# A change to a kernel

A Trainium2 kernel in Tile. Each change is traced through the code before it is run; then its result is given, and at the end why.

## The inputs

The reference program's inputs, by name, type and shape:

~~~text
x: float32 [16, 64, 256]
ctx_768: float32 [16, 1024, 192]
L0_xattn_Wq: float32 [256, 256]
L0_xattn_bq: float32 [256]
L0_xattn_Wk: float32 [256, 192]
L0_xattn_bk: float32 [256]
L0_xattn_Wv: float32 [256, 192]
L0_xattn_bv: float32 [256]
L0_attn_w_qkv: float32 [256, 768]
L0_attn_ln_w: float32 [256]
L0_attn_w_proj: float32 [256, 256]
L0_ffn_gate_w: float32 [8, 256]
L0_ffn_w1: float32 [8, 256, 704]
L0_ffn_w2: float32 [8, 704, 256]
L0_ffn_w3: float32 [8, 256, 704]
L0_ffn_sw1: float32 [256, 384]
L0_ffn_sw2: float32 [384, 256]
L0_ffn_sw3: float32 [256, 384]
L1_xattn_Wq: float32 [256, 256]
L1_xattn_bq: float32 [256]
L1_xattn_Wkv: float32 [512, 192]
L1_xattn_bkv: float32 [512]
L1_xattn_Wo: float32 [256, 256]
L1_xattn_bo: float32 [256]
L1_attn_attention_mask: int32 [4, 512]
L1_attn_ln_attn_g: float32 [256]
L1_attn_ln_attn_b: float32 [256]
L1_attn_Wq: float32 [256, 256]
L1_attn_bq: float32 [256]
L1_attn_Wk: float32 [256, 256]
L1_attn_bk: float32 [256]
L1_attn_Wv: float32 [256, 256]
L1_attn_bv: float32 [256]
L1_attn_ln_conv_g: float32 [256]
L1_attn_ln_conv_b: float32 [256]
L1_attn_conv_w: float32 [256, 64, 4]
L1_attn_conv_b: float32 [256]
L1_attn_ln_boom_g: float32 [256]
L1_attn_ln_boom_b: float32 [256]
L1_attn_Wb: float32 [1024, 256]
L1_attn_bb: float32 [1024]
L1_attn_Wu: float32 [256, 1024]
L1_attn_bu: float32 [256]
L1_ffn_router_W: float32 [256, 8]
L1_ffn_router_b: float32 [8]
L1_ffn_W1: float32 [8, 256, 1024]
L1_ffn_b1: float32 [8, 1024]
L1_ffn_W2: float32 [8, 1024, 256]
L1_ffn_b2: float32 [8, 256]
L2_xattn_Wq: float32 [256, 512]
L2_xattn_Wk: float32 [192, 512]
L2_xattn_Wv: float32 [192, 512]
L2_xattn_Wo: float32 [512, 256]
L2_xattn_bo: float32 [256]
L2_attn_theta_log: float32 [128]
L2_attn_nu_log: float32 [128]
L2_attn_gamma_log: float32 [128]
L2_attn_B_re: float32 [128, 256]
L2_attn_B_im: float32 [128, 256]
L2_attn_C_re: float32 [256, 128]
L2_attn_C_im: float32 [256, 128]
L2_attn_D: float32 [256]
L2_ffn_Wg: float32 [256, 8]
L2_ffn_bg: float32 [8]
L2_ffn_W1: float32 [8, 256, 1024]
L2_ffn_W2: float32 [8, 256, 1024]
L2_ffn_W3: float32 [8, 1024, 256]
L3_xattn_Wq: float32 [256, 512]
L3_xattn_Wk: float32 [192, 512]
L3_xattn_Wv: float32 [192, 512]
L3_xattn_Wo: float32 [512, 256]
L3_xattn_bo: float32 [256]
L3_attn_in_proj_w: float32 [256, 1024]
L3_attn_conv_w: float32 [512, 1, 3]
L3_attn_conv_b: float32 [512]
L3_attn_x_proj_w: float32 [512, 544]
L3_attn_dt_proj_w: float32 [512, 512]
L3_attn_dt_proj_b: float32 [512]
L3_attn_out_proj_w: float32 [512, 256]
L3_attn_A_log: float32 [512, 16]
L3_attn_D_param: float32 [512]
L3_ffn_k0: bool [512, 1024]
L3_ffn_k1: bool [1024, 1024]
L3_ffn_k2: bool [1024, 256]
L3_ffn_s0: float32 []
L3_ffn_s1: float32 []
L3_ffn_s2: float32 []
~~~

## The kernel

This version passes the check below. Parts that the changes do not touch are left out, as marked.

~~~python
from contextlib import ExitStack, nullcontext
from types import SimpleNamespace
import numpy as np
import concourse.bass as bass
import concourse.tile as tile
from concourse import mybir
from concourse.masks import make_causal_mask, make_identity, make_upper_triangular
F32 = mybir.dt.float32
I32 = mybir.dt.int32
U8 = mybir.dt.uint8
AF = mybir.ActivationFunctionType
ALU = mybir.AluOpType
# ... lines 13 to 15 left out
T = B * S
NT = T // 128
KEYS, CD = 1024, 192
HC = CD // 2
NK = KEYS // 128
E = 8
# ... lines 22 to 34 left out
class Net:
    def __init__(self, tc, a):
# ... lines 37 to 42 left out
        self.routed = None
# ... lines 44 to 49 left out
    def mm(self, out, pairs):
        for n, (lhsT, rhs) in enumerate(pairs):
# ... lines 52 to 54 left out
    def warm(self, out, n):
        for _ in range(n):
# ... lines 57 to 68 left out
    def add_to_x(self, i, ps):
        self.nc.vector.tensor_tensor(
            self.xs[:, i, :], self.xs[:, i, :], ps, ALU.add
        )
    def col(self, name, n=0, rows=128):
        at = VEC_AT[name] + n
        return self.vecs[:rows, at : at + 1]
# ... lines 76 to 79 left out
    def pack(self, ahead=True):
# ... lines 81 to 83 left out
        if ahead:
# ... lines 85 to 89 left out
    def carve(self, rows, *shape):
        n = int(np.prod(shape))
        v = self.ring_tile[:rows, self.ring_at : self.ring_at + n]
# ... lines 93 to 96 left out
        elif len(shape) == 3:
# ... lines 98 to 127 left out
    def norm(self, src, eps, out, put):
        nc = self.nc
        for i in range(NT):
# ... lines 131 to 144 left out
    def norm_x(self):
        self.htok = self.act.tile([128, NT, D], F32, tag="htok", name="htok")
        self.hT = self.act.tile([128, 2, T], F32, tag="hT", name="hT")
        self.norm(
            self.xs, 1e-5, lambda i: self.htok[:, i, :],
            lambda i, ps: self.evict(self.hT[:, :, i * 128 : (i + 1) * 128], ps),
        )
    def more_ctx(self, pool):
        for _ in range(2):
# ... lines 154 to 157 left out
            self.ctxT.append(cT)
            self.ctx.append(ck)
# ... lines 160 to 210 left out
    def pack_L0_room(self):
        self.slot()
        rooms = []
        for _ in range(3):
# ... lines 215 to 220 left out
            rooms.append((qs, kT, self.carve(128, D), qk, p16, [p16T[:, j] for j in range(2)]))
        return rooms
    def L0_first(self):
        nc = self.nc
        wq, wk, wv = self.pack(ahead=False)
# ... lines 226 to 231 left out
        def fetch(i):
            got = [self.fetch_ctx(2 * i + par, tokens=False) for par in range(2)]
            for par, (_, ck) in enumerate(got):
                nc.sync.dma_start(ck, self.a["ctx"][2 * i + par])
            return got
        with self.tc.manual_schedule(engines={mybir.EngineType.PE}):
# ... lines 238 to 247 left out
            for half in range(2):
                cols = bass.ts(half, 512)
                for ch in range(2):
                    rows = HC + ch
                    ps = self.misc([rows, 512])
                    self.mm(ps, [(wk[:, o, ch * HC : ch * HC + rows], qT[:, o, cols]) for o in range(2)])
                    self.evict(qp[:rows, ch, cols], ps)
# ... lines 255 to 300 left out
            for n in range(NT + 2):
                got = (n, *scores(n)) if n < NT else None
# ... lines 303 to 327 left out
            while attn.go():
                next(shared, None)
            for _ in shared:
# ... lines 331 to 355 left out
    ):
# ... lines 357 to 367 left out
        def normalized(i):
            if i < 2:
                self.carry(i, self.lp.tile([128, 4, D], F32, tag="p", bufs=2, name="p"))
            else:
                self.carry(i, tag="o", bufs=1)
            mv, rs = self.norm_tile(self.xs[:, i, :], 1e-5)
            o = self.lp.tile([128, D], F32, tag="o", bufs=1, name="o")
            nc.vector.tensor_scalar(o, self.xs[:, i, :], mv[:, 0:1], rs, ALU.subtract, ALU.mult)
            nc.gpsimd.tensor_tensor(self.xs[:, i, :], self.xs[:, i, :], bo, ALU.add)
            hT[i] = self.lp.tile([128, 2, 128], F32, tag="hT", bufs=2, name="hT")
            self.evict(hT[i], self.transposed(o, 0 if i else warm))
        def queries(i):
            ps = large([128, 4, 128])
            for m in range(4):
                self.mm(
                    ps[:, m, :], [(wq[:, c, m * 128 : (m + 1) * 128], hT[i][:, c, :]) for c in range(2)],
                )
            qT = self.lp.tile([128, 4, 128], F32, tag="qT", bufs=1, name="qT")
            nc.vector.tensor_scalar(qT, ps, 64**-0.5, None, ALU.mult)
            qpT[i] = qT, [
                [self.lp.tile([128, 8, S], F32, tag=f"qp{n}", bufs=3, name=f"qp{n}") for _ in range(2)]
                for n in range(2)
            ]
        def with_keys(i, n):
            qT, qp = qpT[i]
            ps = [large([128, 4, 2, S]) for _ in range(2)]
            for hp in range(4):
                for r in range(2):
                    rows = slice(64 * r, 64 * r + 64)
                    self.mm(
                        ps[r][:, hp].rearrange("p b q -> p (b q)"),
                        [(wkT[rows, hp, 128 * n : 128 * n + 128], qT[rows, hp, :])],
# ... lines 400 to 405 left out
        def scores(i, par, g, sums, ctx, between):
            qp = qpT[i][1]
            sc = [self.lps.tile([128, KEYS], F32, tag="sc", bufs=2, name="sc") for _ in range(2)]
            for n in range(2):
                if n and between is not None:
                    with_keys(*between)
                for u in range(2):
                    h = 4 * g + 2 * u
                    for kh in range(2):
                        rows = slice(64 * kh, 64 * kh + 64) if n else slice(0, 128)
                        at = slice(KEYS, KEYS + 512) if n else bass.ts(kh, 512)
                        nc.tensor.matmul(
                            sc[u][:, bass.ts(kh, 512)],
                            qp[n][par][rows, h : h + 2, :].rearrange("p h q -> p (h q)"), ctx[0][rows, at],
# ... lines 420 to 455 left out
        def shares(sums):
# ... lines 457 to 459 left out
            for par in range(2):
                for r in range(2):
                    rows = slice(64 * r, 64 * r + 64)
                    self.mm(
                        pr[32 * r : 32 * r + 4, par, :], [(r8[rows, 4 * par : 4 * par + 4], self.ident[rows, rows])]
# ... lines 465 to 473 left out
        def values(onT):
            ps = [self.misc([128, 2, 128]) for _ in range(2)]
            for n in range(2):
                for hp in range(4):
                    for r in range(2):
                        rows = slice(64 * r, 64 * r + 64)
                        w, x = (
                            (wv0[:, 2 * hp + r, :], onT[0][:, 2 * hp + r]) if n else
                            (wv1[rows, hp, :], onT[1][rows, hp])
                        )
                        nc.tensor.matmul(
                            ps[hp // 2][rows, hp % 2, :], w, x.rearrange("p b q -> p (b q)"),
# ... lines 486 to 494 left out
        with self.tc.manual_schedule(engines={mybir.EngineType.PE}):
            first()
            normalized(0)
            queries(0)
# ... lines 499 to 501 left out
            steps = [(i, par, g) for i in range(NT) for par in range(2) for g in range(2)]
            one = tile = None
            for k in range(len(steps) + 2):
# ... lines 505 to 518 left out
                if one is not None:
                    pT = self.lp.tile([128, NK, 2, 128], F32, tag="pT", bufs=1, name="pT")
                    keys_first(one["p"][0], pT[:, :, 0, :])
# ... lines 522 to 524 left out
                if one is not None:
                    keys_first(one["p"][1], pT[:, :, 1, :])
# ... lines 527 to 529 left out
                if now is not None:
                    between = (i + 1, g) if par and i + 1 < NT else None
# ... lines 532 to 535 left out
                if one is not None:
                    averages(one["x"], pT, one["ctx"][1], one["onT"])
# ... lines 538 to 540 left out
                if one is not None and one["x"][1:] == (1, 1):
                    tile = one
                if now is not None and (par, g) == (0, 1):
                    if i + 2 < NT:
                        normalized(i + 2)
                    if i + 1 < NT:
                        queries(i + 1)
                one = now
# ... lines 549 to 564 left out
    def causal_attention(self, wqkv, wproj):
        nc = self.nc
        s = SimpleNamespace(ready=0, next=0, turned=0, work=[], behind=[])
# ... lines 568 to 575 left out
        self.routed = self.route_setup(2)
        def normalized(i, o):
            x = self.xs[:, i, :]
# ... lines 579 to 581 left out
        def tile(i):
            if not rooms:
                rooms.extend(self.pack(ahead=False))
# ... lines 585 to 606 left out
            for _ in range(3):
# ... lines 608 to 620 left out
            sc = [self.lps.tile([128, 2, 512], F32, tag="sc", bufs=2, name="sc") for _ in range(2)]
            for c in range(2):
                for b in range(2):
                    for j in range(4):
                        rows = slice(32 * j, 32 * j + 32)
                        at = (2 * c + b) * S
                        self.mm(
                            sc[j // 2][:, j % 2, at : at + S],
                            [(qs[rows, c, b].rearrange("p h q -> p (h q)"), kT[rows, c, b * S : (b + 1) * S])],
# ... lines 630 to 643 left out
            for _ in range(3):
# ... lines 645 to 666 left out
            for c in range(2):
                for par in range(2):
                    rows = slice(64 * par, 64 * par + 64)
                    for j in range(4):
                        n = 4 * c + j
                        nc.tensor.matmul(
                            o[32 * j : 32 * j + 32, par, c * 128 : c * 128 + 128],
                            v[rows, 32 * n : 32 * n + 32], p16T[j // 2][rows, 2 * (j % 2) + c, :], start=True, stop=True,
# ... lines 675 to 690 left out
            yield
            yield
            po = self.misc([128, D])
            self.mm(po, [(yT[:, c].rearrange("p r q -> p (r q)"), wproj[:, c, :]) for c in range(2)])
            self.add_to_x(i, po)
            if i % 2:
                s.behind.append(routing(i // 2))
            yield
        def routing(g):
            if not g:
                self.htok = self.act.tile([128, NT, D], F32, tag="htok", name="htok")
                self.hT = self.act.tile([128, 2, T], F32, tag="hT", name="hT")
            for t in range(2):
                i = 2 * g + t
                normalized(i, self.htok[:, i, :])
                self.keep_row(i)
            for _ in range(2):
                yield
            for t in range(2):
                i = 2 * g + t
                cols = slice(i * 128, (i + 1) * 128)
                self.evict(self.hT[:, :, cols], self.transposed(self.htok[:, i, :], (6, 5, 6, 5, 0, 0, 0, 8)[i]))
                yield
            ps = self.misc([128, 2, E])
            for t in range(2):
                cols = slice((2 * g + t) * 128, (2 * g + t + 1) * 128)
                self.mm(ps[:, t, :], [(self.hT[:, c, cols], self.gate_w[:, c, :]) for c in range(2)])
            s.turned = g + 1
            for _ in self.route(self.routed, ps, 2 * g, warm=((12, 2), (11, 0), (2, 4), (6, 0))[g]):
                yield
                yield
        def go():
            if len(s.work) < 3 and s.next < s.ready:
                s.work.append(tile(s.next))
                s.next += 1
            for w in list(s.work):
                if next(w, s) is s:
                    s.work.remove(w)
            if s.behind and next(s.behind[0], s) is s:
                s.behind.pop(0)
            return s.work or s.next < NT or s.behind
        s.go = go
        return s
    def pack_L1_xattn(self):
        self.slot()
        return tuple(self.load(f"L1x_{n}") for n in ("WqT", "K", "V", "Wo")) + (self.load_row("L1x_bo"),)
    def L1_xattn(self):
        nc = self.nc
        wq, wk, wv, wo, bo = self.pack()
        sel, own = self.pair_masks()
        sels = [self.lp.tile([40, 2, 128], F32, name=f"sels{n}") for n in range(2)]
        rTs = [self.lp.tile([40, 2, S], F32, name=f"rT{n}") for n in range(2)]
        for t in sels + rTs:
            nc.gpsimd.memset(t, 0.0)
        for h in range(2):
            nc.sync.dma_start(sels[0][32 * h : 32 * h + 8], sel[:, h])
            for half in range(2):
                at = 64 * half
                nc.sync.dma_start(sels[1][32 * h : 32 * h + 8, :, at : at + 64], sel[:, h, :, 64 - at : 128 - at])
        bias = self.lp.tile([128, D], F32, name="bias")
        def biases():
            bv = self.lp.tile([128, 2, 128], F32, name="bv")
            for c in range(2):
                nc.vector.tensor_scalar(bv[:, c, :], self.ones, self.col("L1x_bv", c), None, ALU.mult)
            ps = self.misc([128, D])
            self.mm(ps, [(bv[:, c, :], wo[:, c, :]) for c in range(2)] + [(self.ones[:1, :], bo)])
# ... lines 757 to 763 stand in the diff
            nc.gpsimd.tensor_tensor(self.xs[:, i, :], self.xs[:, i, :], bias, ALU.add)
            yield
            hT = self.lp.tile([128, 2, 128], F32, tag="hT", bufs=2, name="hT")
            self.evict(hT, self.transposed(o, 0 if i else 18))
            yield
            ps = self.misc([128, 2, 128])
            for m in range(2):
                self.mm(ps[:, m, :], [(wq[:, c, m * 128 : (m + 1) * 128], hT[:, c, :]) for c in range(2)])
            qs[i] = [self.lp.tile([128, 2, 2, 2, S], F32, tag=f"qs{n}", bufs=3, name=f"qs{n}") for n in range(2)]
            for m in range(2):
                for h in range(2):
                    nc.vector.tensor_scalar(
                        qs[i][0][:, m, :, h, :], ps[:, m, :].rearrange("p (b s) -> p b s", s=S),
                        self.col("L1x_bq", m), self.pair4[:, h : h + 1], ALU.add, ALU.mult,
                    )
            for r in range(2):
                nc.sync.dma_start(qs[i][1][64 * r : 64 * r + 64], qs[i][0][64 - 64 * r : 128 - 64 * r])
            yield
        kv = {}
        def keys_values(b):
            cT, _ = self.fetch_cut_ctx(b, tokens=False)
            kT = self.lp.tile([128, 2, KEYS], F32, tag="kT", bufs=2, name="kT")
            v = self.lp.tile([128, NK, D], F32, tag="v", bufs=2, name="v")
            kv[b] = kT, v
            def half(kh):
                return slice(64 * kh, 64 * kh + 64)
            def keys(o):
                cols = slice(o * 128, (o + 1) * 128)
                ps = [self.misc([128, 512]) for _ in range(2)]
                for kh in range(2):
                    nc.tensor.matmul(ps[kh], wk[:, kh, cols], cT[:, bass.ts(kh, 512)], start=True, stop=False)
                for kh in range(2):
                    nc.tensor.matmul(
                        ps[kh], wk[half(kh), 2, cols], cT[half(kh), KEYS : KEYS + 512], start=False, stop=True
                    )
                nc.vector.tensor_scalar(kT[:, o, :512], ps[0], self.col("L1x_bk", o), None, ALU.add)
                nc.scalar.activation(kT[:, o, 512:], ps[1], AF.Identity, bias=self.col("L1x_bk2", o))
            def values(s):
                ps = [self.misc([128, 2, D]) for _ in range(2)]
                for u in range(2):
                    at = (2 * s + u) * 128
                    for kh in range(2):
                        nc.tensor.matmul(
                            ps[kh][:, u, :], cT[:, 512 * kh + at : 512 * kh + at + 128], wv[:, 0, :],
                            start=u == 0, stop=False,
                        )
                for u in range(2):
                    at = (2 * s + u) * 128
                    for kh in range(2):
                        nc.tensor.matmul(
                            ps[kh][:, u, :], cT[half(kh), KEYS + at : KEYS + at + 128], wv[half(kh), 1, :],
                            start=False, stop=u == 1,
                        )
                for kh in range(2):
                    self.evict(v[:, 4 * kh + 2 * s : 4 * kh + 2 * s + 2, :], ps[kh])
            return [lambda: keys(0), lambda: values(0), lambda: keys(1), lambda: values(1)]
        def scores(b, g, sums):
            kT = kv[b][0]
            sc = [self.lps.tile([128, KEYS], F32, tag="sc", bufs=2, name="sc") for _ in range(2)]
            c = g // 2
            for kh in range(2):
                at = bass.ts(kh, 512)
                for u in range(2):
                    j = (2 * g + u + 2 * kh) % 4
                    rows = slice(32 * j, 32 * j + 32)
                    self.mm(
                        sc[u][:, at],
                        [(qs[b // 2][kh][rows, c, b % 2].rearrange("p h q -> p (h q)"), kT[rows, c, at])],
                    )
            return [self.exp_rows(sc[u], sums[:, 2 * g + u : 2 * g + u + 1]) for u in range(2)]
        def averages(b, g, pT, o):
            v = kv[b][1]
            for t in range(NK):
                for u in range(2):
                    n = 2 * g + u
                    j = (n + 2 * t) % 4
                    nc.tensor.matmul(
                        o[32 * j : 32 * j + 32, t % 2, n // 4, :], v[:, t, 32 * n : 32 * n + 32], pT[u][:, t, :],
                        start=t < 2, stop=t >= NK - 2,
                    )
        def shares(sums, par, rT):
            r8 = self.lp.tile([128, 8], F32, tag="r8", bufs=2, name="r8")
            nc.vector.reciprocal(r8, sums)
            pr = self.misc([40, S])
            for h in range(2):
                rows = slice(64 * h, 64 * h + 64)
                self.mm(pr[32 * h : 32 * h + 8, :], [(r8[rows, :], self.ident[rows, rows])])
            for h in range(2):
                nc.scalar.copy(rT[32 * h : 32 * h + 8, par, :], pr[32 * h : 32 * h + 8, :])
        def own_columns(o, ym, par):
            y = ym[:, :, :, par, :]
            nc.vector.tensor_scalar(y, o[:, :, :, :S], own[:, 0:1], None, ALU.mult)
            nc.vector.scalar_tensor_tensor(y, o[:, :, :, S:], own[:, 1:2], y, ALU.mult, ALU.add)
        def weigh(ym, rT):
            ps = self.misc([128, 2, 2, 2, S])
            for e in range(2):
                for c in range(2):
                    self.mm(ps[:, e, c].rearrange("p b q -> p (b q)"), [(sels[e][:, c, :], rT.rearrange("n b q -> n (b q)"))])
            nc.vector.tensor_tensor(ym, ym, ps, ALU.mult)
        def project(i, yT):
            po = self.misc([128, D])
            self.mm(po, [(yT[:, e, c].rearrange("p b q -> p (b q)"), wo[:, 2 * e + c, :]) for e in range(2) for c in range(2)])
# ... lines 866 to 879 stand in the diff
                now, pT = None, []
                if held is not None:
                    hb, hg, p, hs = held
                    for u in range(2):
                        pT.append(self.keys_first(p[u]))
                if k < len(steps):
                    b, g = steps[k]
                    if not g:
                        sums = self.lp.tile([128, 8], F32, tag="sums", bufs=3, name="sums")
                        more = keys_values(b + 1) if b + 1 < B else None
                    if not k:
                        more.pop(0)()
                    now = (b, g, scores(b, g, sums), sums)
                for piece in work.pop((k, "early"), ()):
                    piece()
                if k < len(steps):
                    if more:
                        more.pop(0)()
                    if not b:
# ... lines 899 to 906 stand in the diff
                        o = self.lps.tile([128, 2, 2, 128], F32, tag="o", bufs=1, name="o")
                    averages(hb, hg, pT, o)
                for piece in work.pop((k, "late"), ()):
                    piece()
                if held is not None and hg == 3:
                    i, par = hb // 2, hb % 2
                    if not par:
                        ym = self.lp.tile([128, 2, 2, 2, S], F32, tag="ym", bufs=2, name="ym")
                    own_columns(o, ym, par)
                    work[k + 1, "early"] = [lambda hs=hs, par=par, rT=rTs[i % 2]: shares(hs, par, rT)]
                    if par:
                        work[k + 2, "early"] = [lambda ym=ym, rT=rTs[i % 2]: weigh(ym, rT)]
                        work[k + 3, "late"] = [lambda i=i, ym=ym: project(i, ym)]
                held = now
        del self.room_t
    def gate_logits(self, w, row=None):
        ps = self.misc([128, NT, E])
        for i in range(NT):
            self.mm(
                ps[:, i, :],
                [(self.hT[:, c, i * 128 : (i + 1) * 128], w[:, c, :]) for c in range(2)]
                + ([] if row is None else [(self.ones[:1, :], row)]),
            )
        return ps
    def gate(self, name, n=NT):
        return (self.sb or self.lp).tile([128, n, E], F32, bufs=self.gate_bufs, name=name)
    def over_experts(self, x, op, name, out=None):
        n = x.shape[1]
        r = (self.sb or self.lp).tile([128, n], F32, bufs=self.gate_bufs, name=name) if out is None else out
        self.nc.vector.tensor_reduce(r, x, AX.X, op)
        return r, r.unsqueeze(2).to_broadcast([128, n, E])
    def gate_softmax(self, ps):
        nc = self.nc
        n = ps.shape[1]
        _, mx = self.over_experts(ps, ALU.max, "g_mx")
        p = self.gate("g_p", n)
        nc.vector.tensor_tensor(p, ps, mx, ALU.subtract)
        nc.scalar.activation(p, p, AF.Exp)
        r, _ = self.over_experts(p, ALU.add, "g_sum")
        nc.vector.reciprocal(r, r)
        nc.vector.tensor_tensor(p, p, r.unsqueeze(2).to_broadcast([128, n, E]), ALU.mult)
        return p
    def first_largest(self, x, name, m=None):
        nc = self.nc
        n = x.shape[1]
        _, mx = self.over_experts(x, ALU.max, f"{name}_mx")
        m = self.gate(f"{name}_m", n) if m is None else m
        nc.vector.tensor_tensor(m, x, mx, ALU.is_equal)
        nc.vector.tensor_tensor(m, m, self.down8.unsqueeze(1).to_broadcast([128, n, E]), ALU.mult)
        _, at = self.over_experts(m, ALU.max, f"{name}_at")
        nc.vector.tensor_tensor(m, m, at, ALU.is_equal)
        return m
    def two_largest(self, x, m1=None, m2=None):
        nc = self.nc
        n = x.shape[1]
        m1 = self.first_largest(x, "t1", m1)
        rest = self.gate("t_rest", n)
        nc.vector.scalar_tensor_tensor(rest, m1, -3e38, x, ALU.mult, ALU.add)
        m2 = self.first_largest(rest, "t2", m2)
        both = self.gate("t_both", n)
        nc.vector.tensor_tensor(both, m1, m2, ALU.add)
        return (m1, m2), both
    def route_setup(self, k):
        r = SimpleNamespace()
        t = self.routes.tile([128, 3, NT, E], F32, tag="route", name="route")
        r.masks, r.place = [t[:, n] for n in range(k)], t[:, 2]
        g = self.act.tile([128, 2, NT], F32, tag="route_g", name="route_g")
        r.gates = [g[:, n] for n in range(k)]
        at = self.act.tile([128, 2, NT], I32, tag="route_at", name="route_at")
        r.at = [at[:, n] for n in range(k)]
# ... lines 977 to 979 left out
        if self.routed is None:
# ... lines 981 to 988 left out
    def route(self, r, logits, first, weighed=None, among_chosen=False, warm=(0, 0)):
# ... lines 990 to 995 left out
        if len(masks) == 2:
            _, both = self.two_largest(p, *masks)
# ... lines 998 to 1004 left out
        at = pool.tile([128, k, n], F32, bufs=self.gate_bufs, name="s_at")
        for m, to in zip(masks, (at[:, x] for x in range(k))):
# ... lines 1007 to 1016 left out
        for x in range(k):
            for i in range(n):
# ... lines 1019 to 1024 left out
                which.append((w, c))
# ... lines 1026 to 1033 left out
        if among_chosen:
            _, mx = self.over_experts(p, ALU.max, "g_mx")
# ... lines 1036 to 1039 left out
            g, _ = self.over_experts(w, ALU.add, "g_sum")
# ... lines 1041 to 1043 left out
        for x, m in enumerate(masks):
            g = self.gate("g_of", n) if weighed is None else weighed
            nc.vector.tensor_tensor(g, p, m, ALU.mult)
            self.over_experts(g, ALU.add, "", r.gates[x][:, tiles])
    def L0_weights(self, j, own=""):
        return self.gathered("wa" + own, self.a["L0f_w13"], self.rows[j], j), self.gathered("wb" + own, self.a["L0f_w2r"], self.rows[j], j)
    def shared_part(self, k):
# ... lines 1051 to 1054 left out
        for m in range(3):
            at = slice(m * 128, m * 128 + 128)
            ps = self.lps.tile([128, 2, CHUNK], F32, tag=self.tag, bufs=self.tag_bufs, name="gu")
            for u, w in enumerate((w1, w3)):
# ... lines 1059 to 1068 left out
    def L0_ffn(self):
# ... lines 1070 to 1072 left out
        with self.tc.manual_schedule(engines={mybir.EngineType.PE}):
            experts, part = self.block_experts(self.routed, L0_BLOCKS), self.shared_part(NC - 1)
            next(experts)
            for _ in range(2):
                next(part)
            next(experts, None)
            for _ in part:
                pass
        self.start_pack(self.at)
        def block(j, hb, w13, w2):
# ... lines 1083 to 1086 left out
            for m2 in range(3):
                ps = self.lps.tile([128, 4, 128], F32, tag="gu", bufs=4, name="gu")
                parts = (2 * m2, 2 * m2 + 1, 5 + 2 * m2, 6 + 2 * m2) if m2 < 2 else (4, 9, 10)
                for n, m in enumerate(parts):
# ... lines 1091 to 1105 left out
    def ranks(self, mask, seen, place, warm):
        nc = self.nc
        n = mask.shape[1]
        ahead = self.gate("ahead", n)
        for i in range(n):
            nc.vector.tensor_copy(ahead[:, i, :], seen) if not i else nc.vector.tensor_tensor(
                ahead[:, i, :], ahead[:, i - 1, :], mask[:, i - 1, :], ALU.add
            )
        nc.vector.tensor_tensor(seen, ahead[:, n - 1, :], mask[:, n - 1, :], ALU.add)
        def flat(x):
            return x.rearrange("p i e -> p (i e)")
        def rank():
# ... lines 1118 to 1120 left out
            self.mm(flat(ps), [(self.upto, flat(mask)), (self.ones, flat(ahead))])
            nc.vector.tensor_tensor(place, ps, mask, ALU.mult)
        return rank
    def block_experts(self, r, n_blocks, later=False, warm=0):
# ... lines 1125 to 1136 left out
        nc.vector.tensor_copy(n, end[:1, E - 1 :])
        self.n_blocks = nc.values_load(n, min_val=0, max_val=n_blocks, skip_runtime_bounds_check_because="counted")
        shape = [128, n_blocks, E]
        past = self.act.tile(shape, F32, tag="htok", name="past")
        nc.vector.tensor_tensor(
            past, self.steps[:, :n_blocks].unsqueeze(2).to_broadcast(shape),
            end.unsqueeze(1).to_broadcast(shape), ALU.is_ge,
        )
        of = self.lp.tile([128, n_blocks], F32, name="of")
        nc.vector.tensor_reduce(of, past, AX.X, ALU.add)
        nc.vector.tensor_scalar(of, of, E - 1.0, 128.0, ALU.min, ALU.mult)
        rows = self.routes.tile([128, n_blocks], I32, tag="rows", name="rows")
        nc.vector.tensor_scalar(rows, of, self.lane, None, ALU.add)
        self.rows = [rows] * n_blocks
        yield
        nc.vector.tensor_tensor(past, past, end.unsqueeze(1).to_broadcast(shape), ALU.mult)
        at = self.lp.tile([128, n_blocks], F32, name="at_block")
        nc.vector.tensor_reduce(at, past, AX.X, ALU.max)
        nc.vector.tensor_tensor(at, self.steps[:, :n_blocks], at, ALU.subtract)
        nc.vector.tensor_scalar(at, at, T / 128 - 1.0, None, ALU.min)
        nc.vector.scalar_tensor_tensor(at, of, T / 128 / 128, at, ALU.mult, ALU.add)
        nc.vector.tensor_scalar(at, at, self.lane, None, ALU.is_equal)
        ps = self.misc([128, n_blocks])
        self.mm(ps, [(r.table, at[: E * T // 128])])
        tokens = self.routes.tile([128, n_blocks], I32, tag="tokens", name="tokens")
        nc.vector.tensor_copy(tokens, ps)
        first = self.lp.tile([128, E], F32, name="first")
        nc.vector.tensor_tensor(first, end, nb, ALU.subtract)
        nc.vector.tensor_scalar(first, first, 128.0, 1.0, ALU.mult, ALU.subtract)
        self.tokens = tokens
        if later:
            rows = self.routes.tile([128, n_blocks], I32, name="rows_later")
            behind = self.lp.tile([128, n_blocks], F32, name="behind")
            nc.vector.scalar_tensor_tensor(behind, at, 0.0, of, ALU.mult, ALU.add)
            nc.vector.tensor_scalar(rows, behind, self.lane, None, ALU.add)
            self.rows[1:] = [rows] * (n_blocks - 1)
        for m, to in zip(r.masks, r.at):
            t = self.gate("back_t")
            nc.vector.tensor_tensor(t, r.place, first.unsqueeze(1).to_broadcast([128, NT, E]), ALU.add)
            nc.vector.tensor_tensor(t, t, m, ALU.mult)
            slot, _ = self.over_experts(t, ALU.add, "back_r")
            nc.vector.tensor_copy(to, slot)
    def some_blocks(self, block, weights, few, most):
        zero = self.lp.tile([128, D], F32, tag="yb", bufs=3, name="zero")
        self.nc.gpsimd.memset(zero, 0.0)
        self.nc.sync.dma_start(
            self.ys[few * 128 : most * 128].rearrange("(n p) d -> p n d", p=128),
            zero.unsqueeze(1).to_broadcast([128, most - few, D]),
        )
        def tokens(j, own=""):
            return self.gathered("hb" + own, self.hs, self.tokens, j)
        with self.tc.manual_schedule(engines={mybir.EngineType.Pool}):
            ws = [weights(0)]
            hbs = [tokens(j) for j in range(3)]
            ws += [weights(j) for j in range(1, 3)]
        for j in range(few):
            w = ws[j] if j < 3 else weights(j)
            block(j, hbs[j] if j < 3 else tokens(j), *w)
        with self.tc.If(self.n_blocks > few):
            for j in range(few, most):
                w = weights(j, "_few")
                block(j, tokens(j, "_few"), *w)
    def gathered(self, tag, src, at, j):
        w = self.lp.tile([128, src.shape[-1]], F32, tag=tag, bufs=1 if tag.endswith("_few") else 3, name=tag[:2])
        self.gather_rows(w, src, at[:, j : j + 1])
        return w
# ... lines 1203 to 1216 stand in the diff
        return dT
    def block_out(self, j, po):
        yb = self.lp.tile([128, D], F32, tag="yb", bufs=3, name="yb")
        self.nc.scalar.copy(yb, po)
        self.nc.scalar.dma_start(self.ys[j * 128 : (j + 1) * 128, :], yb)
    def L1_weights(self, j, own=""):
        return self.gathered("wa" + own, self.a["L1f_W1b"], self.rows[j], j), self.gathered("wb" + own, self.a["L1f_W2r"], self.rows[j], j)
    def L1_ffn(self):
        nc = self.nc
        def block(j, hb, w, w2):
            w1, b1, w2 = (
                w[:, : 2 * 1024].rearrange("p (c f) -> p c f", f=1024), w[:, 2 * 1024 :],
                w2.rearrange("p (m f) -> p m f", f=D),
            )
            dT = self.block_tokens(hb, 0 if j else 4)
            hid = self.lp.tile([128, 8, 128], F32, tag="hid", bufs=2, name="hid")
            for m4 in range(2):
                ph = self.lps.tile([128, 4, 128], F32, tag="h", bufs=3, name="ph")
                for u in range(4):
                    m = m4 * 4 + u
                    self.mm(ph[:, u, :], [(w1[:, c, m * 128 : (m + 1) * 128], dT[:, c, :]) for c in range(2)])
                for u in range(4):
                    m = m4 * 4 + u
                    if m % 2:
                        nc.vector.tensor_scalar(hid[:, m, :], ph[:, u, :], b1[:, m : m + 1], 0.0, ALU.add, ALU.max)
                    else:
                        nc.scalar.activation(hid[:, m, :], ph[:, u, :], AF.Relu, bias=b1[:, m : m + 1])
            po = self.lps.tile([128, D], F32, tag="o", bufs=2, name="po")
            self.mm(po, [(hid[:, m, :], w2[:, m, :]) for m in range(8)])
            self.block_out(j, po)
        self.some_blocks(block, self.L1_weights, L1_FEW, L1_BLOCKS)
    def pack_L2_expert(self, e):
        self.slot()
        return self.load("L2f_W1", e), self.load("L2f_W2", e), self.load("L2f_W3", e)
    def L2_ffn(self):
        nc = self.nc
        self.routed = r = self.route_setup(2)
        for _ in self.route(r, self.logits, 0, among_chosen=True, warm=(15, 15)):
            pass
        ps = self.misc([128, E, 2])
        cols = self.ident[:S, :S].rearrange("p (e n) -> p e n", e=E)[:, :, :2]
        nc.tensor.matmul(ps, r.table, cols, start=True, stop=True)
        tokens = self.lp.tile([128, E, 2], I32, name="tokens")
        nc.vector.tensor_copy(tokens, ps)
        first = self.lp.tile([128, E], F32, name="first")
        nc.vector.tensor_scalar(first, self.steps[:, :E], float(CAP), 1.0, ALU.mult, ALU.subtract)
        late = self.gate("late")
        nc.vector.tensor_scalar(late, r.place, float(CAP), None, ALU.is_gt)
        for k, m in enumerate(r.masks):
            t = self.gate("l2_t")
            nc.vector.tensor_tensor(t, late, m, ALU.mult)
            out, _ = self.over_experts(t, ALU.add, f"l2_late{k}")
            nc.vector.tensor_tensor(t, r.place, first.unsqueeze(1).to_broadcast([128, NT, E]), ALU.add)
            nc.vector.tensor_tensor(t, t, m, ALU.mult)
            slot, _ = self.over_experts(t, ALU.add, f"l2_slot{k}")
            inside = self.lp.tile([128, NT], F32, name=f"l2_in{k}")
            nc.vector.tensor_scalar(inside, out, -1.0, 1.0, ALU.mult, ALU.add)
            nc.vector.tensor_tensor(inside, inside, slot, ALU.mult)
            nc.vector.scalar_tensor_tensor(r.at[k], out, float(E * CAP), inside, ALU.mult, ALU.add)
        self.zeros(self.ys[E * CAP : E * CAP + 1])
        for e in range(E):
            w1, w2, w3 = self.pack()
            if e == 3:
                self.early = [
                    self.act.tile([128, 4, 512], F32, tag=tag, name=name)
                    for tag, name in (("htok", "w_xT"), ("hT", "w_dt"))
                ]
                for w, n in zip(self.early, ("xT", "dt")):
                    nc.sync.dma_start(w, self.a[f"L3a_{n}"])
            dT = self.lp.tile([128, 2, CAP], F32, tag="dT", bufs=2, name="dT")
            for v, (s0, n) in enumerate(L2_CUTS):
# ... lines 1288 to 1295 left out
            for m in range(8):
                ps = self.lps.tile([128, 2, CAP], F32, tag="gu", bufs=2, name="gu")
                for u, wu in enumerate((w1, w2)):
# ... lines 1299 to 1326 left out
    def L1_attn(self):
        nc = self.nc
        (cv, *qkv), ((wb, wu, bu), (rw, rb), b2) = self.pack(), self.pack(ahead=False)
        self.lps_close()
        routed, self.gate_bufs = self.route_setup(1), 4
# ... lines 1332 to 1356 left out
        def affine(x, to, g, b, warm=0):
# ... lines 1358 to 1372 left out
        def part(p):
            x = self.xs[:, 2 * p : 2 * p + 2, :]
# ... lines 1375 to 1400 left out
            for m, name in zip(qkv, "qkv"):
                ps = self.misc([128, 2, CHUNK])
                got.append(features(p, name))
# ... lines 1404 to 1458 left out
        def routing(first):
# ... lines 1460 to 1466 left out
            gates = self.gate(f"gates{first}", 4)
            for piece, _ in enumerate(self.route(routed, ps, first, gates, warm=(6, 12) if first else (0, 0))):
                if first and not piece:
                    experts = self.block_experts(routed, L1_BLOCKS, True, 15)
                    next(experts)
                yield
            if first:
                next(experts, None)
            yield
            gTs = []
            for t in range(4):
                pg = self.misc([E, 128])
                nc.tensor.transpose(pg, gates[:, t, :], self.ident)
                gTs.append(self.lp.tile([E, 128], F32, tag="gT", bufs=4, name="gT"))
# ... lines 1481 to 1487 left out
        turns = "0010130134013004314101340301301403101341041134031434234323424242455555"
        with self.tc.manual_schedule(engines={mybir.EngineType.PE}):
            parts = [part(0), part(1), routing(0), part(2), part(3), routing(4)]
            for p in turns:
                next(parts[int(p)])
        self.start_pack(self.at)
        self.routed, self.gate_bufs = routed, 1
# ... lines 1495 to 1501 left out
    def L2_xattn_attn(self):
        with self.tc.manual_schedule(engines={mybir.EngineType.PE}):
# ... lines 1504 to 1508 left out
    def recurrence(self):
        nc = self.nc
        s = SimpleNamespace(ready=0, next=0, work=None)
        w = []
        ex = self.lp.tile([128, 4], F32, name="ex")
        at = VEC_AT["L2a_logs"]
# ... lines 1515 to 1536 left out
        self.htok = self.act.tile([128, NT, D], F32, tag="htok", name="htok")
        self.hT = self.act.tile([128, 2, T], F32, tag="hT", name="hT")
        self.logits = self.act.tile([128, NT, E], F32, name="logits")
# ... lines 1540 to 1561 left out
        def chunk(k):
            if not w:
                w.extend(self.pack(ahead=False))
            br, bi, cr, ci, dd = w
            os = []
            for t in range(2):
                x = self.xs[:, 2 * k + t, :]
                mv, rs = self.norm_tile(x, 1e-5)
                os.append(self.lp.tile([128, D], F32, tag="os", bufs=2, name="os"))
# ... lines 1571 to 1573 left out
            for t in range(2):
                self.evict(hT[:, :, t * 128 : (t + 1) * 128], self.transposed(os[t], 10 if k == NC - 1 and t else 0))
                x = self.xs[:, 2 * k + t, :]
# ... lines 1577 to 1581 left out
            for n, m in enumerate((br, bi)):
# ... lines 1583 to 1586 left out
                bu.append(u)
# ... lines 1588 to 1607 left out
            for _ in range(2):
# ... lines 1609 to 1617 left out
            for i in tiles:
                x = self.xs[:, i, :]
# ... lines 1620 to 1623 left out
            for i in tiles:
                self.evict(
                    self.hT[:, :, i * 128 : (i + 1) * 128], self.transposed(self.htok[:, i, :], 9 if i == NT - 2 else 0)
# ... lines 1627 to 1629 left out
            for t, i in enumerate(tiles):
# ... lines 1631 to 1636 left out
        def go(place=0):
            if place == 3:
                return
            if s.work is None and s.next < NC and s.ready >= 2 * s.next + 2:
                s.work = chunk(s.next)
                s.next += 1
            if s.work is not None and next(s.work, s) is s:
                s.work = None
            return s.work is not None or s.next < NC
# ... lines 1646 to 1654 left out
    def fetch_L3_ffn(self, room):
        got = []
        for (name, f), to in zip((("L3f_k0", 1024), ("L3f_k1", 1024), ("L3f_k2", D)), room):
# ... lines 1658 to 1660 left out
            got.append(v)
        return got
    def L3(self, ctx_pool):
        tc, nc = self.tc, self.nc
        with ExitStack() as stack:
# ... lines 1666 to 1671 left out
            stack.enter_context(tc.manual_schedule(engines={mybir.EngineType.PE}))
# ... lines 1673 to 1686 left out
            for i in range(0, NT, 2):
                while ssm.done < i + 2:
                    ssm.go(hurry=2)
                for n, share in enumerate(dense(i, 2)):
                    if i or n > 1:
                        ssm.go(share, hurry=2)
    def state_space(self):
# ... lines 1694 to 1699 left out
        at = VEC_AT["L3a_A"]
# ... lines 1701 to 1715 left out
        def first():
            w.extend(self.pack(ahead=False))
# ... lines 1718 to 1723 left out
        def weights():
            for n, to in zip(("in", "bc", "out"), (w[0], w[2], w[3])):
# ... lines 1726 to 1729 left out
        def prepare(k):
            win, wdt, wbc, *_ = w
            ug = ugs[k % 2]
            os = []
            for t in range(2):
                x = self.xs[:, 2 * k + t, :]
                mv, rs = self.norm_tile(x, 1e-5)
                os.append(self.sb.tile([128, D], F32, tag="os", bufs=2, name="os"))
# ... lines 1738 to 1782 left out
            nc.scalar.activation(e, e, AF.Ln, bias=self.one)
# ... lines 1784 to 1789 left out
        def fetch(k, c, jp):
            got = []
            for j in range(2):
# ... lines 1793 to 1797 left out
                got.append(rep)
            return got
        def items(k):
# ... lines 1801 to 1813 left out
            for at, (c, jp) in enumerate(slots):
# ... lines 1815 to 1818 left out
                for half in range(2):
                    for j in range(2):
                        das.append(das.pop(0))
# ... lines 1822 to 1866 left out
        def go(share=1.0, hurry=1):
            for _ in range(hurry):
                if s.prep is None and s.prepared < NC and s.ready >= 2 * s.prepared + 2 and s.prepared <= s.done // 2 + 1:
                    s.prep = prepare(s.prepared)
                got = None if s.prep is None else next(s.prep, s)
# ... lines 1872 to 1881 left out
            while s.work is not None and s.credit >= 1:
                s.credit -= 1
                if next(s.work, s) is s:
# ... lines 1885 to 1892 left out
    def dense_setup(self):
# ... lines 1894 to 1921 left out
        def dense(first, tiles):
            hT = self.lp.tile([128, 2, CHUNK], F32, tag="hT", bufs=1, name="hT")
            for t in range(tiles):
                x = self.xs[:, first + t, :]
# ... lines 1926 to 1930 left out
            def layer(name, w, x, chunks, k):
                r = self.lp.tile([128, 8, CHUNK], F32, tag=name, bufs=1, name=name)
                for m in range(8):
# ... lines 1934 to 1936 left out
                    if m % 2 or chunks > 2:
                        next(others, None)
# ... lines 1939 to 1942 left out
            for t in range(tiles):
# ... lines 1944 to 1946 left out
                nc.vector.scalar_tensor_tensor(
                    self.xs[:, i, :], po, sc[:, 2:3], self.xs[:, i, :], ALU.mult, ALU.add
                )
                nc.sync.dma_start(out[:, i, :], self.xs[:, i, :])
                yield 1.0
        return dense
    def constants(self, pool):
# ... lines 1954 to 1960 left out
        self.one = self.ones[:, :1]
# ... lines 1962 to 1978 left out
        self.row = pool.tile([128, NT], F32, name="row")
        nc.gpsimd.iota(
            self.row, pattern=[[128, NT]], base=1, channel_multiplier=1, allow_small_or_imprecise_dtypes=True
# ... lines 1982 to 2003 left out
    def run(self, layers):
# ... lines 2005 to 2016 left out
        self.loaded, self.at, self.ctx_n = {}, 0, 0
# ... lines 2018 to 2033 left out
        with (
            tc.tile_pool(name="const", bufs=1) as const,
# ... lines 2036 to 2039 left out
        ):
# ... lines 2041 to 2044 left out
            self.xs = const.tile([128, NT, D], F32, name="xs")
            for i in (slice(0, 1), slice(1, 4), slice(4, NT)):
                nc.sync.dma_start(self.xs[:, i, :], a["x"][:, i, :])
# ... lines 2048 to 2074 left out
def arrange(i):
# ... lines 2076 to 2093 left out
        at = slice(64 * (g % 2), 64 * (g % 2) + 64)
# ... lines 2095 to 2109 left out
    out = {
# ... lines 2111 to 2113 left out
        "vecs": np.concatenate([vec[n] for n, _ in VECS], 1),
# ... lines 2115 to 2176 left out
~~~

## The check

Each version is built for the chip and then run in the instruction-level simulator with its race detector on. The run must end, and the outputs must be finite and agree with the reference within bounds. A version can fail by a data race, a semaphore race, a deadlock, NaN or inf, wrong values, a read of memory that it has not written, or a refusal by the build. The simulator fills memory that was never written with NaN and refuses most reads of bytes that still belong to an earlier tile. Tile gives a tile its slot at its first write; tiles of one tag take their slots in the order in which the code first writes them, while other ready work may be reordered; a deadlock over slots is found when the kernel is built.

## Change 1, to the kernel above

~~~diff
--- before.py
+++ after.py
@@ -757,7 +757,9 @@
             nc.scalar.copy(bias, ps)
         qs = {}
         def queries(i):
-            self.carry(i)
+            add = self.asked(i)
+            yield
+            add()
             mv, rs = self.norm_tile(self.xs[:, i, :], 1e-5)
             o = self.lp.tile([128, D], F32, tag="o", bufs=2, name="o")
             nc.vector.tensor_scalar(o, self.xs[:, i, :], mv[:, 0:1], rs, ALU.subtract, ALU.mult)
@@ -866,14 +868,21 @@
             self.add_to_x(i, po)
         self.room_t = self.misc
         with self.tc.manual_schedule(engines={mybir.EngineType.PE, mybir.EngineType.DVE}):
+            turns = [queries(i) for i in range(3)]
+            next(turns[0])
+            pieces = keys_values(0)
+            pieces[0]()
+            pieces[1]()
+            next(turns[0])
+            next(turns[1])
+            pieces[2]()
+            next(turns[0])
             biases()
-            for piece, turn in zip(keys_values(0), (None, *[queries(0)] * 3)):
-                piece()
-                if turn is not None:
-                    next(turn)
-        with self.tc.manual_schedule(engines={mybir.EngineType.PE}):
+            next(turns[0])
+            pieces[3]()
+            next(turns[2])
             held, work = None, {}
-            one, two = queries(1), queries(2)
+            _, one, two = turns
             ahead = (one,), (one, two), (one, two), (two,)
             steps = [(b, g) for b in range(B) for g in range(4)]
             for k in range(len(steps) + 4):
@@ -899,8 +908,9 @@
                         for turn in ahead[g]:
                             next(turn)
                     elif b % 2 == 0 and g < 3 and b // 2 + 2 < NT:
-                        if not g:
-                            ahead = queries(b // 2 + 2)
+                        next(ahead)
+                    elif b % 2 and g == 3 and b // 2 + 3 < NT:
+                        ahead = queries(b // 2 + 3)
                         next(ahead)
                 if held is not None:
                     if not hg:
@@ -1203,14 +1213,21 @@
     def gather_rows(self, out, src, at):
         return self.nc.gpsimd.indirect_dma_start(out, None, src, bass.IndirectOffsetOnAxis(ap=at, axis=0))
     def carry(self, i, room=None, tag="back", bufs=4):
+        self.asked(i, room, tag, bufs)()
+    def asked(self, i, room=None, tag="back", bufs=4):
         if self.routed is None:
-            return
-        for n, (at, g) in enumerate(zip(self.routed.at, self.routed.gates)):
+            return lambda: None
+        rows = []
+        for n, at in enumerate(self.routed.at):
             y = self.lp.tile([128, D], F32, tag=tag, bufs=bufs, name="back") if room is None else room[:, n, :]
             self.gather_rows(y, self.ys, at[:, i : i + 1])
-            self.nc.vector.scalar_tensor_tensor(
-                self.xs[:, i, :], y, g[:, i : i + 1], self.xs[:, i, :], ALU.mult, ALU.add
-            )
+            rows.append(y)
+        def add():
+            for y, g in zip(rows, self.routed.gates):
+                self.nc.vector.scalar_tensor_tensor(
+                    self.xs[:, i, :], y, g[:, i : i + 1], self.xs[:, i, :], ALU.mult, ALU.add
+                )
+        return add
     def block_tokens(self, hb, warm=0):
         dT = self.lp.tile([128, 2, 128], F32, tag="dT", bufs=2, name="dT")
         self.evict(dT, self.transposed(hb, warm))
~~~

### Trace

1. The diff, hunk by hunk.
   - `queries(i)`: `self.carry(i)` becomes `add = self.asked(i)`, a `yield`, then `add()`. This touches tag "back" and `self.xs`, and the generator goes from three yields to four.
   - Opening of `L1_xattn`: `turns` holds three generators. The four pieces of `keys_values(0)`, the `next` calls and `biases()` are reordered. One PE and DVE manual schedule now covers what were two blocks.
   - Step loop: at even `b`, `next(ahead)` alone; at odd `b`, g == 3, a new generator for tile `b // 2 + 3` is made and advanced once.
   - `carry`/`asked`: the gathers are issued first, and the multiply-adds move into a closure.

2. `asked` and `carry`. For k = 2 masks, two "back" tiles of [128, D] are gathered into `rows`, and `add()` runs the same `scalar_tensor_tensor` with `g[:, i : i + 1]` on each. The operands are those of the old loop: y, a [128,1] gate and xs. `zip(rows, self.routed.gates)` pairs in the same order as `zip(self.routed.at, self.routed.gates)`. With `routed` None, a no-op lambda is returned, so `add()` stays callable. The `carry` callers with a `room` still get `room[:, n, :]`, since `asked` passes it through. The trailing `()` makes `carry` complete at once, and the two gathers are merely both traced before the first add.
   The layer 0 caller `self.carry(i, tag="o", bufs=1)` deserves a question. Two tiles of tag "o" with one slot are now gathered before either is consumed: the second gather needs the slot that the first holds until its add. The add comes later in the code. Gathers sit on the Pool queue and adds on DVE, and in that block only PE is manually scheduled. The first add depends only on the first gather, so it can run while the second gather waits for the slot. No cycle follows from the printed lines.

3. "back" slots in `L1_xattn`: four slots, two per call. `turns[0]` takes slots 0 and 1, `turns[1]` takes 2 and 3, and `turns[2]` takes 0 and 1 again. The first `next(turns[2])` is traced after the second `next(turns[0])`, which carries the add that frees slots 0 and 1. In the loop, `turns[1]`'s add is at g = 0 and `turns[2]`'s at g = 1. Tile 3's gathers come at b = 1, g = 3, after both, so the slots are free.

4. Yield count of `queries`. The yields come after `asked`; after the Pool add of `bias`; after the `evict` of hT; and after the DMA of `qs[i][1]`. Each generator therefore takes four `next` calls.
   - `turns[0]`: before the pieces, after `pieces[1]()`, after `pieces[2]()`, after `biases()`. Four.
   - `one`: one early, then `ahead[0]`, `[1]`, `[2]`. Four.
   - `two`: one early, then `ahead[1]`, `[2]`, `[3]`. Four.
   - Tile 3: b = 1, g = 3 once, then b = 2, g = 0, 1, 2. Four, ahead of its use by `qs[b // 2]` at b = 6.
   - Last: odd b needs `b // 2 + 3 < NT`, and even b two higher needs `b // 2 + 2 < NT`. At b = 2m+1 the first reads m + 3 < NT. At b = 2m+2 the second reads m + 3 < NT. The conditions agree, so no StopIteration and no stray `next` on a tuple.

5. What each of those `next` calls reads. The second leg of `queries(0)` runs `add()`, `norm_tile`, the `tensor_scalar` into `o`, then
   `nc.gpsimd.tensor_tensor(self.xs[:, i, :], self.xs[:, i, :], bias, ALU.add)`.
   Who writes `bias` first? The tile is made by `bias = self.lp.tile([128, D], F32, name="bias")`, which writes nothing. The one printed writer is `nc.scalar.copy(bias, ps)`, the end of `biases()`, which runs only when `biases()` is called.

6. Order before: `biases()` was called ahead of the zip loop, so the copy was traced before the first use. Order now: `next(turns[0])`, `pieces[0]()`, `pieces[1]()`, `next(turns[0])` (reads `bias`), `next(turns[1])`, `pieces[2]()`, `next(turns[0])`, `biases()`. The read of `bias` for tile 0 is traced before its write.

7. Could the scheduler put the write first anyway? Dependencies are drawn from the traced access history. At the read there is no earlier write, so no RAW edge exists. The later copy gets a WAR edge behind the read, which forbids the copy from coming first. The manual schedule covers PE and DVE only, and cannot turn that edge round. Nor could a Python closure defer it, since `bias` is an argument evaluated when the second leg runs.

8. Could the bytes be valid by chance? A tile gets its slot at its first write, and this one has none at the read. The lines between that might fill it do not exist: `bv` and `ps` inside `biases()` are other tiles, and the memsets cover only `sels` and `rTs`. So the read finds memory that is unwritten or still another tile's. Were it let through, NaN would go into `xs[:, 0, :]`, but the read itself comes first.

9. Remaining places. `hT` and `o` have two slots each, and at most two generators hold them at once. `turns[1]`'s second leg is at k = 0 in the loop, after `biases()`, so tiles 1 and up read a written `bias`. `pieces[3]()`, the second half of `keys`/`values`, precedes the loop. The first `scores` at k = 0 needs `qs[0]`, made by the third and fourth legs of `turns[0]`, which are complete.

10. Weighing: the slot and yield accounting close. The early read of `bias` is certain on every schedule, since the trace order fixes it. The forecast is a read of memory never written, met at tile 0 of this attention. A build refusal of the slotless read is the next likeliest form.

Verdict before the run: it reads memory that it has not written, or goes out of bounds (chance of passing: 3 in 100).

### Result

The version read memory that it had not written, or went out of bounds.

~~~text
RuntimeError: Attempt to read data for sbuf tensor bias_4110 (id: 654) accessed memory that's potentially conflicting with
  - hid1_3563 (line 1095, 
~~~

## Trying a fix

Steps 5 to 8 found this fault: `bias_4110` is the unwritten `bias` that the second leg of `turns[0]` reads, and `hid1_3563`, with line 1095, is the earlier tile on those bytes. The message is cut there. `biases()` must precede that leg.

~~~diff
--- before.py
+++ after.py
@@ -874,9 +874,9 @@
             pieces[0]()
             pieces[1]()
+            biases()
             next(turns[0])
             next(turns[1])
             pieces[2]()
             next(turns[0])
-            biases()
             next(turns[0])
             pieces[3]()
~~~

The copy into `bias` is now traced before the add that reads it, for tile 0 and every later tile. `biases()` still runs once, and each query generator still advances four times. The move shifts one `misc` tile in the PE and DVE order, but its copy needs nothing from the queries. The remaining risk is an ordering fault in the longer DVE manual schedule, which the early refusal may have hidden. Chance of passing: 88 in 100.

The patched version passed the check.

The pass confirms that tracing `biases()` ahead of the second `next(turns[0])` is enough, and that the longer PE and DVE manual schedule holds no further fault the check can see; the patched version was not run on a chip. The patch cures the fault. It gives up only the later place of `biases()`, between the last two legs of `turns[0]`. The early gathers and the split add stay.

## Why change 1 failed

The rule, from the stated check, is that most reads of bytes that still belong to an earlier tile are refused. In the kernel before change 1, `biases()` ran ahead of the loop that first advanced `queries(0)`, and that call order was all that protected the read.

A chip would be harmed too (not run): the Pool add would put leftover bytes into the residual rows of tile 0, because by the code no write of `bias` precedes it.

The trace in hindsight. The forecast was right, and by the real cause. Steps 5 to 7 decided it. One slip in step 9: "`pieces[3]()`, the second half of `keys`/`values`" is `values(1)` alone, `keys(1)` being `pieces[2]`. It bears on nothing. Another slip is in step 4: the even `b` it pairs with an odd `b` is one higher, not two, as its own `b = 2m+1` and `b = 2m+2` show; the conclusion there holds. The yield count of four per generator and the four "back" slots recount correctly. Step 8 left open whether the bytes were unwritten or another tile's; the message points to another tile, so that step's NaN would more likely have been that tile's old values. Step 2's name "layer 0 caller" is not supported: the header of the function that holds the call is among the lines left out, and `L1_attn` leaves a `self.routed` made by `route_setup(1)`, with which such a call gathers one "o" tile; with the one that `L2_ffn` makes by `route_setup(2)` it gathers two. The patched version keeps that "o" call as it was and passed, so the doubt closes for the check. No second fault showed. No deciding line was left out.

To carry over. When a change splits a generator into legs and reorders its `next` calls around a setup function, find for each leg the tiles it reads and check that each one is written, in the order of the trace, before the leg reads it.
